# Reordering of the second pipeline's slot body on the Vector and Tensor engines (gate-logit evacuation, attention-probability transposes)

A Trainium2 kernel in raw Bass, reviewed for correctness before it was run.

## The reference

~~~python
import numpy as np
import jax
import jax.numpy as jnp
def _softmax(x, axis=-1):
    return jax.nn.softmax(x, axis=axis)
def _gelu(x):
    return jax.nn.gelu(x, approximate=True)
def _silu(x):
    return jax.nn.silu(x)
def _sigmoid(x):
    return jax.nn.sigmoid(x)
def _layernorm(x, axis=-1, eps=1e-05):
    m = jnp.mean(x, axis=axis, keepdims=True)
    v = jnp.var(x, axis=axis, keepdims=True)
    return (x - m) / jnp.sqrt(v + eps)
def _scatter_add(tgt, idx, src, axis=0):
    return tgt.at[idx].add(src)
def _segment_sum(src, seg, n):
    return jax.ops.segment_sum(src, seg, n)
kernel_name = 'mk_xattn_ffn_d1_seqx_r8_f9d2fc'
def setup_inputs(seed: int=0):
    np.random.seed(seed)
    _w = jnp.asarray
    def _rec_inputs():
        import jax
        import jax.numpy as jnp
        _rk = jax.random.key(seed)
        x = 0.002226 + 0.9996 * jax.random.normal(jax.random.fold_in(_rk, 1), (64, 64, 128), jnp.float32)
        _lenS = 64 - jax.random.randint(jax.random.fold_in(_rk, 7), (64,), 0, max(1, 64 // 4) + 1, jnp.int32)
        _lenS2 = 64 - jax.random.randint(jax.random.fold_in(_rk, 8), (64,), 0, max(1, 64 // 4) + 1, jnp.int32)
        _ctx_1024P = jax.random.normal(jax.random.fold_in(_rk, 11), (64, 16, 128), jnp.float32)
        _ctx_1024c = jax.random.dirichlet(jax.random.fold_in(_rk, 511), 0.3 * jnp.ones((16,), jnp.float32), (64, 64))
        _ctx_1024t = jnp.einsum('bsk,bkd->bsd', _ctx_1024c, _ctx_1024P)
        _ctx_1024t = _ctx_1024t * jax.lax.rsqrt(jnp.mean(jnp.square(_ctx_1024t)) + 1e-12) * 0.953939
        ctx_1024 = -7.10856e-05 + 0.999911 * (_ctx_1024t + 0.3 * jax.random.normal(jax.random.fold_in(_rk, 611), (64, 64, 128), jnp.float32))
        return (x, ctx_1024)
    x, ctx_1024 = _rec_inputs()
    def _L0_xattn_setup():
        import jax, jax.numpy as jnp
        import numpy as np
        DIM = 128
        HEAD_DIM = 64
        NUM_HEADS = 8
        INNER = HEAD_DIM * NUM_HEADS
        ROT_DIM = HEAD_DIM
        ROPE_BASE = 10000.0
        EPS = 1e-05
        def layer_norm(x, g, b):
            mu = jnp.mean(x, axis=-1, keepdims=True)
            var = jnp.var(x, axis=-1, keepdims=True)
            return (x - mu) * jax.lax.rsqrt(var + EPS) * g + b
        def rope_rotate_k(k):
            n = k.shape[1]
            half = ROT_DIM // 2
            inv_freq = 1.0 / ROPE_BASE ** (jnp.arange(0, ROT_DIM, 2, dtype=jnp.float32) / ROT_DIM)
            theta = jnp.arange(n, dtype=jnp.float32)[:, None] * inv_freq[None, :]
            angles = jnp.concatenate([theta, theta], axis=-1)
            cos = jnp.cos(angles)[None, :, None, :].astype(k.dtype)
            sin = jnp.sin(angles)[None, :, None, :].astype(k.dtype)
            k_rope, k_pass = (k[..., :ROT_DIM], k[..., ROT_DIM:])
            neg_half = jnp.concatenate([-k_rope[..., half:], k_rope[..., :half]], axis=-1)
            k_rope = k_rope * cos + neg_half * sin
            return jnp.concatenate([k_rope, k_pass], axis=-1)
        key = jax.random.key(seed)
        ks = jax.random.split(key, 5)
        b, n, m = (8, 1024, 64)
        s = 1.0 / np.sqrt(DIM)
        return {'x': jax.random.normal(ks[0], (b, n, DIM), jnp.float32), 'latents': jax.random.normal(ks[1], (b, m, DIM), jnp.float32), 'gamma_x': jnp.ones((DIM,), jnp.float32), 'beta_x': jnp.zeros((DIM,), jnp.float32), 'gamma_l': jnp.ones((DIM,), jnp.float32), 'beta_l': jnp.zeros((DIM,), jnp.float32), 'Wq': jax.random.normal(ks[2], (DIM, INNER), jnp.float32) * s, 'Wkv': jax.random.normal(ks[3], (DIM, 2 * INNER), jnp.float32) * s, 'Wo': jax.random.normal(ks[4], (INNER, DIM), jnp.float32) * (1.0 / np.sqrt(INNER))}
    _L0_xattn_all = _L0_xattn_setup()
    _L0_xattn_in = {k: v for k, v in _L0_xattn_all.items() if k in ('gamma_x', 'beta_x', 'gamma_l', 'beta_l', 'Wq', 'Wkv', 'Wo')}
    del _L0_xattn_all
    def _L0_ffn_setup():
        import jax, jax.numpy as jnp
        import numpy as np
        B, S, H, NH, E, F = (4, 128, 128, 16, 8, 512)
        D = H // NH
        EPS = 1e-05
        def _layernorm(x, g, b):
            mu = jnp.mean(x, axis=-1, keepdims=True)
            var = jnp.var(x, axis=-1, keepdims=True)
            return (x - mu) * jax.lax.rsqrt(var + EPS) * g + b
        key = jax.random.key(seed)
        ks = jax.random.split(key, 16)
        s = 0.02
        return {'x': jax.random.normal(ks[0], (B, S, H), jnp.float32), 'ln1_g': jnp.ones((H,), jnp.float32), 'ln1_b': jnp.zeros((H,), jnp.float32), 'ln2_g': jnp.ones((H,), jnp.float32), 'ln2_b': jnp.zeros((H,), jnp.float32), 'wq': jax.random.normal(ks[1], (H, H), jnp.float32) * s, 'bq': jnp.zeros((H,), jnp.float32), 'wk': jax.random.normal(ks[2], (H, H), jnp.float32) * s, 'bk': jnp.zeros((H,), jnp.float32), 'wv': jax.random.normal(ks[3], (H, H), jnp.float32) * s, 'bv': jnp.zeros((H,), jnp.float32), 'wo': jax.random.normal(ks[4], (H, H), jnp.float32) * s, 'bo': jnp.zeros((H,), jnp.float32), 'gate_w': jax.random.normal(ks[5], (H, E), jnp.float32) * s, 'gate_b': jnp.zeros((E,), jnp.float32), 'w1': jax.random.normal(ks[6], (E, H, F), jnp.float32) * s, 'b1': jnp.zeros((E, F), jnp.float32), 'w2': jax.random.normal(ks[7], (E, F, H), jnp.float32) * s, 'b2': jnp.zeros((E, H), jnp.float32)}
    _L0_ffn_all = _L0_ffn_setup()
    _L0_ffn_in = {k: v for k, v in _L0_ffn_all.items() if k in ('ln1_g', 'ln1_b', 'ln2_g', 'ln2_b', 'wq', 'bq', 'wk', 'bk', 'wv', 'bv', 'wo', 'bo', 'gate_w', 'gate_b', 'w1', 'b1', 'w2', 'b2')}
    del _L0_ffn_all
    return {'x': x, 'ctx_1024': ctx_1024, 'L0_xattn_gamma_x': _L0_xattn_in['gamma_x'], 'L0_xattn_beta_x': _L0_xattn_in['beta_x'], 'L0_xattn_gamma_l': _L0_xattn_in['gamma_l'], 'L0_xattn_beta_l': _L0_xattn_in['beta_l'], 'L0_xattn_Wq': _L0_xattn_in['Wq'], 'L0_xattn_Wkv': _L0_xattn_in['Wkv'], 'L0_xattn_Wo': _L0_xattn_in['Wo'], 'L0_ffn_ln1_g': _L0_ffn_in['ln1_g'], 'L0_ffn_ln1_b': _L0_ffn_in['ln1_b'], 'L0_ffn_ln2_g': _L0_ffn_in['ln2_g'], 'L0_ffn_ln2_b': _L0_ffn_in['ln2_b'], 'L0_ffn_wq': _L0_ffn_in['wq'], 'L0_ffn_bq': _L0_ffn_in['bq'], 'L0_ffn_wk': _L0_ffn_in['wk'], 'L0_ffn_bk': _L0_ffn_in['bk'], 'L0_ffn_wv': _L0_ffn_in['wv'], 'L0_ffn_bv': _L0_ffn_in['bv'], 'L0_ffn_wo': _L0_ffn_in['wo'], 'L0_ffn_bo': _L0_ffn_in['bo'], 'L0_ffn_gate_w': _L0_ffn_in['gate_w'], 'L0_ffn_gate_b': _L0_ffn_in['gate_b'], 'L0_ffn_w1': _L0_ffn_in['w1'], 'L0_ffn_b1': _L0_ffn_in['b1'], 'L0_ffn_w2': _L0_ffn_in['w2'], 'L0_ffn_b2': _L0_ffn_in['b2']}
def reference(x, ctx_1024, L0_xattn_gamma_x, L0_xattn_beta_x, L0_xattn_gamma_l, L0_xattn_beta_l, L0_xattn_Wq, L0_xattn_Wkv, L0_xattn_Wo, L0_ffn_ln1_g, L0_ffn_ln1_b, L0_ffn_ln2_g, L0_ffn_ln2_b, L0_ffn_wq, L0_ffn_bq, L0_ffn_wk, L0_ffn_bk, L0_ffn_wv, L0_ffn_bv, L0_ffn_wo, L0_ffn_bo, L0_ffn_gate_w, L0_ffn_gate_b, L0_ffn_w1, L0_ffn_b1, L0_ffn_w2, L0_ffn_b2):
    import jax
    import jax.numpy as jnp
    def _L0_xattn_ref(x, latents, gamma_x, beta_x, gamma_l, beta_l, Wq, Wkv, Wo):
        import jax, jax.numpy as jnp
        import numpy as np
        DIM = 128
        HEAD_DIM = 64
        NUM_HEADS = 8
        INNER = HEAD_DIM * NUM_HEADS
        ROT_DIM = HEAD_DIM
        ROPE_BASE = 10000.0
        EPS = 1e-05
        def layer_norm(x, g, b):
            mu = jnp.mean(x, axis=-1, keepdims=True)
            var = jnp.var(x, axis=-1, keepdims=True)
            return (x - mu) * jax.lax.rsqrt(var + EPS) * g + b
        def rope_rotate_k(k):
            n = k.shape[1]
            half = ROT_DIM // 2
            inv_freq = 1.0 / ROPE_BASE ** (jnp.arange(0, ROT_DIM, 2, dtype=jnp.float32) / ROT_DIM)
            theta = jnp.arange(n, dtype=jnp.float32)[:, None] * inv_freq[None, :]
            angles = jnp.concatenate([theta, theta], axis=-1)
            cos = jnp.cos(angles)[None, :, None, :].astype(k.dtype)
            sin = jnp.sin(angles)[None, :, None, :].astype(k.dtype)
            k_rope, k_pass = (k[..., :ROT_DIM], k[..., ROT_DIM:])
            neg_half = jnp.concatenate([-k_rope[..., half:], k_rope[..., :half]], axis=-1)
            k_rope = k_rope * cos + neg_half * sin
            return jnp.concatenate([k_rope, k_pass], axis=-1)
        b, n, _ = x.shape
        m = latents.shape[1]
        h, d = (NUM_HEADS, HEAD_DIM)
        scale = d ** (-0.5)
        xn = layer_norm(x, gamma_x, beta_x)
        ln = layer_norm(latents, gamma_l, beta_l)
        q = (ln @ Wq).reshape(b, m, h, d)
        kv_x = xn @ Wkv
        k_x, v_x = (kv_x[..., :INNER], kv_x[..., INNER:])
        kv_l = ln @ Wkv
        k_l, v_l = (kv_l[..., :INNER], kv_l[..., INNER:])
        k_x = k_x.reshape(b, n, h, d)
        v_x = v_x.reshape(b, n, h, d)
        k_x = rope_rotate_k(k_x)
        q = jnp.transpose(q, (0, 2, 1, 3)) * scale
        k_x = jnp.transpose(k_x, (0, 2, 1, 3))
        v_x = jnp.transpose(v_x, (0, 2, 1, 3))
        k_l = jnp.transpose(k_l.reshape(b, m, h, d), (0, 2, 1, 3))
        v_l = jnp.transpose(v_l.reshape(b, m, h, d), (0, 2, 1, 3))
        k = jnp.concatenate([k_x, k_l], axis=2)
        v = jnp.concatenate([v_x, v_l], axis=2)
        sim = jnp.einsum('bhid,bhjd->bhij', q, k)
        attn = jax.nn.softmax(sim, axis=-1)
        out = jnp.einsum('bhij,bhjd->bhid', attn, v)
        out = jnp.transpose(out, (0, 2, 1, 3)).reshape(b, m, INNER)
        return out @ Wo
    def _L0_ffn_ref(x, ln1_g, ln1_b, ln2_g, ln2_b, wq, bq, wk, bk, wv, bv, wo, bo, gate_w, gate_b, w1, b1, w2, b2):
        import jax, jax.numpy as jnp
        import numpy as np
        B, S, H, NH, E, F = (4, 128, 128, 16, 8, 512)
        D = H // NH
        EPS = 1e-05
        def _layernorm(x, g, b):
            mu = jnp.mean(x, axis=-1, keepdims=True)
            var = jnp.var(x, axis=-1, keepdims=True)
            return (x - mu) * jax.lax.rsqrt(var + EPS) * g + b
        b, s, h = x.shape
        hn = _layernorm(x, ln1_g, ln1_b)
        q = (hn @ wq + bq).reshape(b, s, NH, D).transpose(0, 2, 1, 3)
        k = (hn @ wk + bk).reshape(b, s, NH, D).transpose(0, 2, 1, 3)
        v = (hn @ wv + bv).reshape(b, s, NH, D).transpose(0, 2, 1, 3)
        scores = jnp.einsum('bhqd,bhkd->bhqk', q, k) / jnp.sqrt(jnp.float32(D))
        attn = jax.nn.softmax(scores, axis=-1)
        o = jnp.einsum('bhqk,bhkd->bhqd', attn, v)
        o = o.transpose(0, 2, 1, 3).reshape(b, s, h)
        x = x + (o @ wo + bo)
        hn2 = _layernorm(x, ln2_g, ln2_b).reshape(-1, h)
        logits = hn2 @ gate_w + gate_b
        idx = jnp.argmax(logits, axis=-1)
        mid = jax.nn.relu(jnp.einsum('th,ehf->etf', hn2, w1) + b1[:, None, :])
        y = jnp.einsum('etf,efh->eth', mid, w2) + b2[:, None, :]
        moe = y[idx, jnp.arange(hn2.shape[0])]
        return x + moe.reshape(b, s, h)
    x = x + _L0_xattn_ref(ctx_1024, _layernorm(x, axis=-1), L0_xattn_gamma_x, L0_xattn_beta_x, L0_xattn_gamma_l, L0_xattn_beta_l, L0_xattn_Wq, L0_xattn_Wkv, L0_xattn_Wo)
    x = x + _L0_ffn_ref(_layernorm(x, axis=-1), L0_ffn_ln1_g, L0_ffn_ln1_b, L0_ffn_ln2_g, L0_ffn_ln2_b, L0_ffn_wq, L0_ffn_bq, L0_ffn_wk, L0_ffn_bk, L0_ffn_wv, L0_ffn_bv, L0_ffn_wo, L0_ffn_bo, L0_ffn_gate_w, L0_ffn_gate_b, L0_ffn_w1, L0_ffn_b1, L0_ffn_w2, L0_ffn_b2)
    return x
_drawn_inputs = setup_inputs
def setup_inputs(seed=0):
    import zlib
    import numpy as np
    out = dict(_drawn_inputs(seed))
    spreads = {'L0_xattn_gamma_x': (1.0, 0.2),
     'L0_xattn_beta_x': (0.0, 0.1),
     'L0_xattn_gamma_l': (1.0, 0.2),
     'L0_xattn_beta_l': (0.0, 0.1),
     'L0_ffn_ln1_g': (1.0, 0.6),
     'L0_ffn_ln1_b': (0.0, 0.8),
     'L0_ffn_ln2_g': (1.0, 0.2),
     'L0_ffn_ln2_b': (0.0, 0.406),
     'L0_ffn_bq': (0.0, 0.8),
     'L0_ffn_bk': (0.0, 0.8),
     'L0_ffn_bv': (0.0, 0.464),
     'L0_ffn_bo': (0.0, 0.1),
     'L0_ffn_gate_b': (0.0, 0.1),
     'L0_ffn_b1': (0.0, 0.542),
     'L0_ffn_b2': (0.0, 0.1)}
    factors = {'L0_ffn_wq': 8.0, 'L0_ffn_wk': 8.0, 'L0_ffn_wv': 4.866, 'L0_ffn_wo': 3.183}
    for name, (base, spread) in spreads.items():
        noise = np.random.default_rng([zlib.crc32(name.encode()), seed]).standard_normal(out[name].shape)
        drawn = base * np.exp(spread * noise) if base else spread * noise
        out[name] = jnp.asarray(drawn.astype(out[name].dtype))
    for name, factor in factors.items():
        out[name] = (out[name] * factor).astype(out[name].dtype)
    return out
~~~

## The kernel before

This version passed the check below.

Parts that the change does not touch are left out, as marked.

~~~python
from contextlib import ExitStack
import numpy as np
import concourse.bass as bass
from concourse import mybir
F32 = mybir.dt.float32
I32 = mybir.dt.int32
U32 = mybir.dt.uint32
ALU = mybir.AluOpType
ACT = mybir.ActivationFunctionType
AX = mybir.AxisListType
P = 128
B, S, D = 64, 64, 128
XH, XD = 8, 64
PAIRS = XH // 2
FH, FD = 16, 8
QUADS = 4
E, F = 8, 512
FC = F // P
EPS = 1e-5
TILES = B // 2
GB = 4
GROUPS = B // GB
UN = 8
ITER = B // UN
N = B * S
BLOCKS = N // P + E - 1
ROW = 2 * D + 1
NOWHERE = float(1 << 20)
VW = 34
C_ID, C_COS, C_SIN, C_TRI, C_HH = 0, 128, 192, 256, 384
C_E8, C_BLK, C_TOK, C_LNM, C_LNA = 388, 396, 396 + BLOCKS, 397 + BLOCKS, 398 + BLOCKS
C_W = 399 + BLOCKS
R_GX, R_BX, R_GL, R_BL, R_BO, R_G2, R_B2, R_GATE, R_MB2 = 0, 1, 2, 3, 4, 5, 6, 7, 8
R_N = 8 + E
K_G1, K_B1, K_BQ, K_BK, K_BV0, K_BV1, K_G2, K_B2, K_MB1 = range(9)
K_N = K_MB1 + E * FC
# ... lines 37 to 54 left out
def build(nc, kv_rows, x_tiles, consts, rows, cols, proj_w, xo_w, ffn_w, moe_w1, moe_w2, out):
    with ExitStack() as ctx:
        def sb(name, shape, dt=F32):
            return ctx.enter_context(nc.sbuf_tensor(name, shape, dt))
        def psum(name):
            return ctx.enter_context(nc.psum_tensor(name, [P, 512], F32))
        def sem(name):
            return ctx.enter_context(nc.semaphore(name))
# ... lines 63 to 105 left out
        kT = [pw[:, (2 + i) * GB * S:(3 + i) * GB * S] for i in range(2)]
        vb = [sb(f"vb{i}", [P, GB * QUADS * VW]) for i in range(2)]
        df = kvn
        on = [sb(f"on{i}", [P, S]) for i in range(2)]
# ... lines 110 to 134 left out
        NR = 6
# ... lines 136 to 142 left out
        sorted_rows = nc.dram_tensor("sorted_rows", [BLOCKS * P, ROW], F32).ap()
# ... lines 144 to 267 left out
        bS, bPT, bU, bO, bQ, bK, bX = bk[0:2], bk[2], bk[3], bk[4], bk[5], bk[6], bk[7]
        def t_of(i, j, lag):
            return (UN // 2) * i + (j - lag) // 2
        def payx(t, n):
# ... lines 272 to 340 left out
        def _(pool):
# ... lines 342 to 441 left out
            def slot2(i, j):
# ... lines 443 to 445 left out
                if jj == 2 and valid(g + 2, GROUPS):
                    a_bias(g + 2)
                if j % 2 == 1 and valid(t_of(i, j, 5), TILES):
                    b_scale(t_of(i, j, 5), ((j - 5) // 2) % 2)
                if j % 2 == 1 and valid(t_of(i, j, 7), TILES):
                    b_affine(t_of(i, j, 7), ((j - 7) // 2) % 2)
            pool.wait_ge(x1_done, TILES)
            pipeline(pool, slot2, first=2)
# ... lines 454 to 476 left out
        def _(act):
# ... lines 478 to 551 left out
            def oT_copy(s, i, j):
                act.wait_ge(f_onT_psum, s + 1)
                jb = (j - 4) % 4
                if jb % 2 == 0:
                    wait(act, f_wo_psum, t_of(i, j, 4) - 1)
                for h in range(2):
                    last = act.activation(oT[jb // 2][64 * h:64 * h + 64, S * (jb % 2):S * (jb % 2) + S],
# ... lines 559 to 566 left out
            def slot2(i, j):
# ... lines 568 to 574 left out
                if jj == 3 and valid(g + 2, GROUPS):
                    hnT_copy(g + 2, par)
                if j % 2 == 0 and valid(t_of(i, j, 8), TILES):
                    gT_copy(t_of(i, j, 8), ((j - 8) // 2) % 2)
                if jj == 2 and valid(g + 1, GROUPS):
                    v_copy(g + 1, (par + 1) % 2)
# ... lines 581 to 601 left out
        def _(dve):
# ... lines 603 to 651 left out
                dve.reciprocal(rsum[q][:, 0:PAIRS], esum[q][:, 0:PAIRS]).then_inc(recip_done, 1)
            def residual(t):
                dve.wait_ge(o_psum, t + 1)
                if isinstance(t, int) and t == 0:
                    dve.wait_ge(x_in, 16)
                xt = x1[:, bass.ts(t, D)]
                dve.tensor_tensor(xt, bO[:, 0:D], xt, ALU.add).then_inc(x1_done, 1)
            def slot(i, j):
                s, g, jj, par = UN * i + j, 2 * i + j // GB, j % GB, j // GB
                g_half[0] = i + 1
                if valid(s, B):
                    row_max(s, j % 2)
                if valid(s - 1, B):
                    pT_copy(s - 1, (j - 1) % 2)
                if jj == 0 and valid(g, GROUPS):
                    kvu_copy(g, par)
                if jj == 0 and valid(g + 2, GROUPS):
                    ln_stats(g + 2, par)
                if jj == 1 and valid(g + 2, GROUPS):
                    ln_apply(g + 2, par)
                if valid(s, B):
                    recip(s, j % 2)
                if valid(g + 1, GROUPS):
                    rope(GB * (g + 1) + jj, jj)
                if j % 2 == 1 and valid(t_of(i, j, 3), TILES):
                    residual(t_of(i, j, 3))
            pipeline(dve, slot)
            dve.wait_ge(ffn_in, 32)
            dve.wait_ge(x1_done, TILES)
            dve.wait_ge(z_ready, GROUPS)
            def a_stats(g, par):
                wait(dve, a_mv, g)
                apart(dve)
                for b in range(2):
                    last = dve.bn_stats(st6[:, 6 * b:6 * b + 6], x1[:, bass.ds(g * (2 * D) + b * D, D)])
                last.then_inc(a_own, 1)
                dve.wait_ge(a_own, g + 1)
                wait(dve, a_sc, g - 1)
                apart(dve)
                for b in range(2):
                    last = dve.bn_aggr(mv[par][:, 2 * b:2 * b + 2], st6[:, 6 * b:6 * b + 6])
                last.then_inc(a_mv, 1)
            def a_apply(g, par):
                dve.wait_ge(a_sc, g + 1)
                wait(dve, hT_psum, g - 1)
                for b in range(2):
                    xt = x1[:, bass.ds(g * (2 * D) + b * D, D)]
                    dve.tensor_scalar(h2z[par][:, b * D:(b + 1) * D], xt, mv[par][:, 2 * b:2 * b + 1],
                                      sc[par][:, 2 + b:3 + b], ALU.subtract, ALU.mult).then_inc(a_z, 1)
                    dve.tensor_scalar(pay[:, bass.ds(g * (2 * ROW) + (b * ROW + D), D)], xt,
                                      mv[par][:, 2 * b:2 * b + 1], sc[par][:, b:b + 1], ALU.subtract,
                                      ALU.mult).then_inc(a_h, 1)
            def qk_copy(g, par):
                dve.wait_ge(qk_psum, g + 1)
                wait(dve, f_s_psum, GB * (g - 1))
                dve.tensor_scalar(qT[par][:], bk[5][:, 0:GB * S], colv[:, K_BQ:K_BQ + 1], None, ALU.add)
                dve.tensor_scalar(kT[par][:], bk[5][:, GB * S:2 * GB * S], colv[:, K_BK:K_BK + 1], None,
                                  ALU.add).then_inc(qk_done, 1)
            def f_row_max(s, q):
                dve.wait_ge(f_s_psum, s + 1)
                sv = bS[q][:].rearrange("p (a k) -> p a k", a=8)
                wait(dve, f_sub, s - 1)
                dve.tensor_reduce(nmax[q][:], sv, AX.X, ALU.max, negate=True).then_inc(f_max, 1)
                dve.wait_ge(f_max, s + 1)
                wait(dve, f_exp, s - 1)
                dve.tensor_tensor(df[q].rearrange("p (a k) -> p a k", a=8), sv,
                                  nmax[q].rearrange("p (a k) -> p a k", k=1).to_broadcast([P, 8, S]),
                                  ALU.add).then_inc(f_sub, 1)
            def f_norm(s, q):
                dve.wait_ge(f_o_psum, s + 1)
                wait(dve, f_on, s - 1)
                ov = bk[3][:, 0:QUADS * VW].rearrange("p (a w) -> p a w", w=VW)
                rv = rsum[q].rearrange("p (a two) -> p a two", two=2)
                dve.reciprocal(rv, ov[:, :, 32:34]).then_inc(f_rec, 1)
                dve.wait_ge(f_rec, s + 1)
                wait(dve, f_onT_psum, s - 1)
                for h in range(2):
                    pp = slice(64 * h, 64 * h + 64)
                    last = dve.tensor_tensor(
                        on[q][pp, :].rearrange("p (a b d) -> p a b d", a=QUADS, b=2),
                        ov[pp, :, 0:32].rearrange("p a (b h d) -> p a b h d", b=2, h=2)[:, :, :, h, :],
                        rsum[q][pp, :].rearrange("p (a b d) -> p a b d", a=QUADS, d=1)
                        .to_broadcast([64, QUADS, 2, FD]), ALU.mult)
                last.then_inc(f_on, 1)
            def xf_add(t):
                dve.wait_ge(f_wo_psum, t + 1)
                if isinstance(t, int):
                    dve.wait_ge(a_res, t // 2 + 1)
                else:
                    dve.wait_ge(a_res, a_need[0])
                xv = payx(t, 1)[:, 0, :]
                dve.tensor_tensor(xv, bk[7][:, 0:D], xv, ALU.add).then_inc(xf_done, 1)
            a_need = [None]
            def b_stats(t, par):
                dve.wait_ge(xf_done, t + 1)
                wait(dve, b_mv, t)
                apart(dve)
                dve.bn_stats(st6t[:], payx(t, 1)[:, 0, :]).then_inc(b_own, 1)
                dve.wait_ge(b_own, t + 1)
                wait(dve, b_sc, t - 1)
                wait(dve, b_z, t - 1)
                apart(dve)
                dve.bn_aggr(mvt[par][:], st6t[:]).then_inc(b_mv, 1)
            def b_apply(t, par):
                dve.wait_ge(b_sc, t + 1)
                wait(dve, gT_psum, t - 1)
                wait(dve, b_g, t - 1)
                dve.tensor_scalar(hz[par][:], payx(t, 1)[:, 0, :], mvt[par][:, 0:1], sct[par][:, 0:1],
                                  ALU.subtract, ALU.mult).then_inc(b_z, 1)
            def lg_copy(t):
                dve.wait_ge(lg_psum, t + 1)
                dve.tensor_tensor(lg[:, bass.ts(t, E)], bk[7][:, 128:128 + E],
                                  rowb[:, R_GATE * D:R_GATE * D + E], ALU.add).then_inc(lg_done, 1)
            def slot2(i, j):
                s, g, jj, par = UN * i + j, 2 * i + j // GB, j % GB, j // GB
                if valid(s - 4, B):
                    f_norm(s - 4, j % 2)
                if valid(s, B):
                    f_row_max(s, j % 2)
                if j % 2 == 1 and valid(t_of(i, j, 5), TILES):
                    t = t_of(i, j, 5)
                    a_need[0] = 2 * i + (j - 5) // 4 + 1
                    xf_add(t)
                if j % 2 == 0 and valid(t_of(i, j, 6), TILES):
                    b_apply(t_of(i, j, 6), ((j - 6) // 2) % 2)
                if j % 2 == 0 and valid(t_of(i, j, 8), TILES):
                    lg_copy(t_of(i, j, 8))
                if jj == 0 and valid(g + 1, GROUPS):
                    qk_copy(g + 1, (par + 1) % 2)
                if j % 2 == 1 and valid(t_of(i, j, 5), TILES):
                    b_stats(t_of(i, j, 5), ((j - 5) // 2) % 2)
                if jj == 0 and valid(g + 2, GROUPS):
                    a_stats(g + 2, par)
                if jj == 2 and valid(g + 2, GROUPS):
                    a_apply(g + 2, par)
            pipeline(dve, slot2, first=2)
            steps = [0]
            def step(ins):
                steps[0] += 1
                ins.then_inc(route, 1)
                dve.wait_ge(route, steps[0])
            def te(t):
                return t.rearrange("p (t e) -> p t e", e=E)
            def over_e(t):
                return t.rearrange("p (t e) -> p t e", e=1).to_broadcast([P, TILES, E])
            def over_t(t):
                return t.rearrange("p (t e) -> p t e", t=1).to_broadcast([P, TILES, E])
            dve.wait_ge(lg_done, TILES)
            step(dve.tensor_reduce(rmx[:], te(lg[:]), AX.X, ALU.max))
            step(dve.tensor_tensor(te(ra), te(lg[:]), over_e(rmx[:]), ALU.is_ge))
            step(dve.tensor_tensor(te(rb), te(ra), over_t(cst[:, C_E8:C_E8 + E]), ALU.mult))
            step(dve.tensor_reduce(rmx[:], te(rb), AX.X, ALU.min))
            dve.tensor_tensor(te(oh[:]), over_t(cst[:, C_E8:C_E8 + E]), over_e(rmx[:]),
                              ALU.is_equal).then_inc(oh_ready, 1)
            dve.wait_ge(cnt_psum, 1)
            step(dve.tensor_copy(rcnt, bk[1][:, 0:TILES * E]))
            step(dve.tensor_copy(rpre, bk[0][:, 0:TILES * E]))
            src, dst, k = rcnt, ra, 1
            while k < TILES:
                dve.tensor_copy(dst[:, 0:k * E], src[:, 0:k * E])
                step(dve.tensor_tensor(dst[:, k * E:], src[:, k * E:], src[:, 0:(TILES - k) * E], ALU.add))
                src, dst, k = dst, (rb if dst is ra else ra), 2 * k
            total = src[:, (TILES - 1) * E:TILES * E]
            step(dve.tensor_scalar(sm8[0][:], total, float(P - 1), None, ALU.add))
            step(dve.tensor_copy(i8[0][:], sm8[0][:]))
            step(dve.tensor_scalar(i8[1][:], i8[0][:], 7, None, ALU.arith_shift_right))
            step(dve.tensor_copy(sm8[1][:], i8[1][:]))
            a, b, k = sm8[1], sm8[2], 1
            while k < E:
                dve.tensor_copy(b[:, 0:k], a[:, 0:k])
                step(dve.tensor_tensor(b[:, k:E], a[:, k:E], a[:, 0:E - k], ALU.add))
                a, b, k = b, (sm8[3] if b is sm8[2] else sm8[2]), 2 * k
            step(dve.tensor_tensor(sm8[4][:], a[:], sm8[1][:], ALU.subtract))
            step(dve.tensor_scalar(sm8[5][:], sm8[4][:], float(P), None, ALU.mult))
            step(dve.tensor_tensor(dst, src, rcnt, ALU.subtract))
            step(dve.tensor_tensor(rpre, rpre, dst, ALU.add))
            step(dve.tensor_tensor(te(rpre), te(rpre), over_t(sm8[5][:]), ALU.add))
            step(dve.tensor_tensor(rpre, rpre, oh[:], ALU.mult))
            step(dve.tensor_reduce(posf[:], te(rpre), AX.X, ALU.add))
            dve.tensor_copy(pos[:], posf[:]).then_inc(pos_ready, 1)
            step(dve.tensor_tensor(cmpb.rearrange("p (n e) -> p n e", e=E),
                                   sm8[4].rearrange("p (n e) -> p n e", n=1).to_broadcast([P, BLOCKS, E]),
                                   cst[:, C_BLK:C_BLK + BLOCKS].rearrange("p (n e) -> p n e", e=1)
                                   .to_broadcast([P, BLOCKS, E]), ALU.is_le))
            step(dve.tensor_reduce(eidf[:], cmpb.rearrange("p (n e) -> p n e", e=E), AX.X, ALU.add))
            step(dve.tensor_scalar(eidf[:], eidf[:], -1.0, None, ALU.add))
            dve.tensor_copy(eid[:], eidf[:]).then_inc(eid_ready, 1)
            dve.wait_ge(eid_ready, 1)
            def hT_copy(n, q):
                dve.wait_ge(m_hT_psum, n + 1)
                wait(dve, m_1_psum, n - 1)
                dve.tensor_copy(hT[q], bk[0][:, 0:P]).then_inc(m_hT, 1)
            def relu_half(n, q, e):
                dve.wait_ge(m_T_psum, n + 1)
                wait(dve, m_2_psum, n - 1)
                for c in (2, 3):
                    last = dve.tensor_scalar(mT[q][:, c * P:(c + 1) * P], bk[4][:, (c - 2) * P:(c - 1) * P],
                                             colv[:, bass.ds(e * FC + (K_MB1 + c), 1)], 0.0, ALU.add, ALU.max)
                last.then_inc(m_T_dve, 1)
            def result(n, q, r, e):
                dve.wait_ge(m_2_psum, n + 1)
                wait(dve, m_y, n - 1)
                dve.tensor_tensor(yb[q], bk[5 + q][:, 0:D], rowb[:, bass.ds(e * D + R_MB2 * D, D)],
                                  ALU.add).then_inc(m_yb, 1)
                dve.wait_ge(m_yb, n + 1)
                sent = n // 2 if isinstance(n, int) else n_half[0]
                wait(dve, out_sent[q], 16 * sent)
                dve.tensor_copy(ids[q][:], hr[r][:, 2 * D:ROW]).then_inc(m_ids, 1)
                dve.tensor_tensor(ys[q], yb[q], hr[r][:, D:2 * D], ALU.add).then_inc(m_y, 1)
            n_half = [None]
            def slot3(n, k):
                e1 = expert(dve, n - 1) if valid(n - 1, BLOCKS) else None
                e2 = expert(dve, n - 2) if valid(n - 2, BLOCKS) else None
                if valid(n - 2, BLOCKS):
                    result(n - 2, k % 2, (k - 2) % NR, e2)
                if valid(n + 1, BLOCKS):
                    hT_copy(n + 1, (k + 1) % 2)
                if valid(n - 1, BLOCKS):
                    relu_half(n - 1, (k - 1) % 2, e1)
            for n in range(-2, NR):
                slot3(n, n % NR)
            with dve.Fori(1, (BLOCKS - 1) // NR) as i:
                for k in range(NR):
                    n_half[0] = 3 * i + (k - 2) // 2
                    slot3(NR * i + k, k)
            for n in range(NR * ((BLOCKS - 1) // NR), BLOCKS + 4):
                slot3(n, n % NR)
        @block.tensor
        def _(pe):
            pe.wait_ge(consts_in, 16)
            pe.wait_ge(weights_in, 32)
            for p in range(PAIRS):
                last = pe.transpose(bS[0][:, p * P:(p + 1) * P], wv[:, p * P:(p + 1) * P], ident)
            last.then_inc(wvT_ready, 1)
            pe.wait_ge(wvT_copied, 1)
            for h in range(2):
                for p in range(PAIRS):
                    last = pe.matmul(bk[1 + h][:, p * D:(p + 1) * D], wvT[64 * h:64 * h + 64, p * P:(p + 1) * P],
                                     xo[64 * h:64 * h + 64, p * D:(p + 1) * D], start=True, stop=True)
                last.then_inc(wvo_ready, 1)
            pe.wait_ge(wvo_copied, 2)
            def kv_transposes(g, par):
                pe.wait_ge(kvn_ready, g + 1)
                wait(pe, kvT_ready, g)
                for b in range(GB):
                    last = pe.transpose(bX[:, b * P:(b + 1) * P], group(kvn[par], b), ident)
                last.then_inc(kvT_psum, 1)
            def project(n, g, par, p):
                if p == 0:
                    pe.wait_ge(kvT_ready, g + 1)
                kv = kvT[par].rearrange("p (b k) -> p b k", b=GB)
                wait(pe, qkl_done, n)
                half = GB * S
                w = slice(p * P, (p + 1) * P)
                pe.matmul(bQ[:, 0:half], wq[:, w], kv[:, :, S:2 * S], start=True, stop=True)
                pe.matmul(bQ[:, half:2 * half], wk[:, w], kv[:, :, S:2 * S], start=True, stop=True).then_inc(qkl_psum, 1)
                wait(pe, rope_mul, n)
                pe.matmul(bK[:, 0:half], wk[:, w], kv[:, :, 0:S], start=True, stop=True)
                pe.matmul(bK[:, half:2 * half], wks[:, w], kv[:, :, 0:S], start=True, stop=True).then_inc(kxr_psum, 1)
            def scores(s, g, par, b, q):
                if b == 0:
                    pe.wait_ge(qkl_done, GB * (g + 1))
                    pe.wait_ge(rope_done, GB * (g + 1))
                wait(pe, exp_done, s - 1)
                for p in range(PAIRS):
                    last = pe.matmul(bS[q][:, p * P:(p + 1) * P], qbd[par][p][:, b * P:(b + 1) * P],
                                     kk[par][p][:, b * P:(b + 1) * P], start=True, stop=True)
                last.then_inc(s_psum, 1)
            def p_transposes(s, q):
                pe.wait_ge(p_norm, s + 1)
                wait(pe, pT_done, s)
                for p in range(PAIRS):
                    last = pe.transpose(bPT[:, p * P:(p + 1) * P], pr[q][:, p * P:(p + 1) * P], ident)
                last.then_inc(pT_psum, 1)
            def values(s, g, par, b, q):
                pe.wait_ge(pT_done, s + 1)
                pe.wait_ge(kvu_ready, g + 1)
                wait(pe, u_done, s)
                pe.matmul(bU[:], group(kvu[par], b), prT[q][:], start=True, stop=True).then_inc(u_psum, 1)
            def outputs(t, q):
                pe.wait_ge(u_done, 2 * t + 2)
                wait(pe, x1_done, t)
                for h in range(XH):
                    col = ((h % 2) * PAIRS + h // 2) * D
                    last = pe.matmul(bO[:, 0:D], uT[q][:, h * P:(h + 1) * P], wvo[:, col:col + D],
                                     start=(h == 0), stop=(h == XH - 1))
                last.then_inc(o_psum, 1)
            def slot(i, j):
                s, g, jj, par = UN * i + j, 2 * i + j // GB, j % GB, j // GB
                if valid(s, B):
                    scores(s, g, par, jj, j % 2)
                if valid(s - 1, B):
                    p_transposes(s - 1, (j - 1) % 2)
                if valid(g + 1, GROUPS):
                    project(GB * (g + 1) + jj, g + 1, (par + 1) % 2, jj)
                if valid(s - 1, B):
                    gp = g if jj else g - 1
                    values(s - 1, gp, par if jj else (par + 1) % 2, (jj - 1) % GB, (j - 1) % 2)
                if j % 2 == 1 and valid(t_of(i, j, 3), TILES):
                    outputs(t_of(i, j, 3), ((j - 3) // 2) % 2)
                if jj == 3 and valid(g + 2, GROUPS):
                    kv_transposes(g + 2, par)
            pipeline(pe, slot)
            pe.wait_ge(ffn_in, 32)
            pe.wait_ge(x1_done, TILES)
            pe.wait_ge(u_done, B)
            pe.wait_ge(zeros_set, 6)
            def h_transposes(g, par):
                pe.wait_ge(a_z, 2 * g + 2)
                wait(pe, hnT_ready, g)
                for b in range(2):
                    last = pe.transpose(bk[4][:, b * P:(b + 1) * P], h2z[par][:, b * D:(b + 1) * D], ident)
                last.then_inc(hT_psum, 1)
            def qk(g, par):
                pe.wait_ge(hnT_ready, g + 1)
                wait(pe, qk_done, g)
                pe.matmul(bk[5][:, 0:GB * S], fwq, hnT[par], start=True, stop=True)
                pe.matmul(bk[5][:, GB * S:2 * GB * S], fwk, hnT[par], start=True, stop=True).then_inc(qk_psum, 1)
            def v(g, par):
                wait(pe, v_done, g)
                for b in range(2):
                    last = pe.matmul(bk[6][:, b * P:(b + 1) * P], hnT[par][:, b * P:(b + 1) * P], fwv,
                                     start=True, stop=True)
                last.then_inc(v_psum, 1)
            def f_scores_wait(s, i, par, b):
                if b == 0:
                    pe.wait_ge(qh_in[par], 16 * FH * (i + 1))
                wait(pe, f_sub, s - 1)
            def f_scores_quad(s, par, b, q, a):
                for k in range(2):
                    n = b * FH + 4 * a + 2 * k
                    last = pe.matmul(bS[q][:, (2 * a + k) * S:(2 * a + k + 1) * S], qh[par][:, n * S:(n + 2) * S],
                                     kT[par][:, b * S:(b + 1) * S], start=True, stop=True)
                if a == QUADS - 1:
                    last.then_inc(f_s_psum, 1)
            def f_transposes_wait(s):
                pe.wait_ge(f_exp, s + 1)
                wait(pe, f_pT_done, s)
            def f_transpose(s, q, a):
                last = pe.transpose(bk[2][:, a * P:(a + 1) * P], pr[q][:, a * P:(a + 1) * P], ident)
                if a == QUADS - 1:
                    last.then_inc(f_pT_psum, 1)
            def f_values_wait(s, g):
                pe.wait_ge(f_pT_done, s + 1)
                pe.wait_ge(v_done, g + 1)
                wait(pe, f_on, s)
                wait(pe, f_oT_done, s)
            def f_values(s, par, b, q, a):
                n = b * QUADS + a
                last = pe.matmul(bk[3][:, a * VW:(a + 1) * VW], prT[q][:, a * P:(a + 1) * P],
                                 vb[par][:, n * VW:(n + 1) * VW], start=True, stop=True)
                if a == QUADS - 1:
                    last.then_inc(f_o_psum, 1)
            def on_transpose(s, q):
                pe.wait_ge(f_on, s + 1)
                wait(pe, f_oT_done, s)
                apart(pe)
                pe.transpose(bk[3][0:64, 256:384], on[q][:], ident).then_inc(f_onT_psum, 1)
            def wo(t, q):
                pe.wait_ge(f_oT_done, 2 * t + 2)
                wait(pe, xf_done, t)
                wait(pe, lg_done, t - 1)
                pe.matmul(bk[7][:, 0:D], oT[q][:], fwo, start=True, stop=True).then_inc(f_wo_psum, 1)
            def g_transpose(t, q):
                pe.wait_ge(b_z, t + 1)
                if valid(t + 1, TILES):
                    pe.wait_ge(xf_done, t + 2)
                else:
                    pe.wait_ge(lg_done, t)
                wait(pe, gT_done, t)
                pe.transpose(bk[7][:, 256:384], hz[q][:], ident).then_inc(gT_psum, 1)
            def gate(t, q):
                pe.wait_ge(gT_done, t + 1)
                wait(pe, lg_done, t)
                pe.matmul(bk[7][:, 128:128 + E], gT[q][:], gatew, start=True, stop=True).then_inc(lg_psum, 1)
            def slot2(i, j):
                s, g, jj, par = UN * i + j, 2 * i + j // GB, j % GB, j // GB
                if valid(s, B):
                    f_scores_wait(s, i, par, jj)
                old = jj < 3
                for a in range(QUADS):
                    if valid(s, B):
                        f_scores_quad(s, par, jj, j % 2, a)
                    if a == 0 and valid(s - 2, B):
                        f_transposes_wait(s - 2)
                    if valid(s - 2, B):
                        f_transpose(s - 2, j % 2, a)
                    if a == 1 and valid(s - 4, B):
                        on_transpose(s - 4, j % 2)
                    if a == 2 and j % 2 == 0 and valid(t_of(i, j, 8), TILES):
                        g_transpose(t_of(i, j, 8), ((j - 8) // 2) % 2)
                if jj == 0 and valid(g + 1, GROUPS):
                    qk(g + 1, (par + 1) % 2)
                    v(g + 1, (par + 1) % 2)
                if jj == 3 and valid(g + 2, GROUPS):
                    h_transposes(g + 2, par)
                if valid(s - 3, B):
                    f_values_wait(s - 3, g - 1 if old else g)
                    for a in range(QUADS):
                        f_values(s - 3, (par + old) % 2, (jj - 3) % GB, (j - 3) % 2, a)
                if j % 2 == 0 and valid(t_of(i, j, 8), TILES):
                    gate(t_of(i, j, 8), ((j - 8) // 2) % 2)
                if j % 2 == 1 and valid(t_of(i, j, 5), TILES):
                    wo(t_of(i, j, 5), ((j - 5) // 2) % 2)
            pipeline(pe, slot2, first=2)
            pe.wait_ge(oh_ready, 1)
            pe.matmul(bk[0][:, 0:TILES * E], cst[:, C_TRI:C_TRI + P], oh[:], start=True, stop=True)
            pe.wait_ge(ones128_set, 1)
            pe.matmul(bk[1][:, 0:TILES * E], ones128[:], oh[:], start=True, stop=True).then_inc(cnt_psum, 1)
            pe.wait_ge(moe_in, 32)
            pe.wait_ge(eid_ready, 1)
            def rows_transpose(n, r):
                pe.wait_ge(hr_in[r], 16 * turn(n))
                wait(pe, m_hT, n)
                pe.transpose(bk[0][:, 0:P], hr[r][:, 0:D], ident).then_inc(m_hT_psum, 1)
            def turn(n):
                return n // NR + 1 if isinstance(n, int) else n_turn[0]
            n_turn = [None]
            def layer1(n, q, e):
                pe.wait_ge(m_hT, n + 1)
                wait(pe, m_mid, n - 1)
                pe.matmul(bk[1 + q][:], hT[q], w1s[:, bass.ds(e * F, F)], start=True, stop=True).then_inc(m_1_psum, 1)
            def mid_transposes(n, q):
                pe.wait_ge(m_mid, n + 1)
                wait(pe, m_T_act, n)
                wait(pe, m_T_dve, n)
                for c in range(FC):
                    last = pe.transpose(bk[3 + c // 2][:, (c % 2) * P:(c % 2 + 1) * P], mid[q][:, c * P:(c + 1) * P], ident)
                last.then_inc(m_T_psum, 1)
            def layer2(n, q, e):
                pe.wait_ge(m_T_act, n + 1)
                pe.wait_ge(m_T_dve, n + 1)
                wait(pe, m_yb, n - 1)
                for c in range(FC):
                    last = pe.matmul(bk[5 + q][:, 0:D], mT[q][:, c * P:(c + 1) * P],
                                     w2s[:, bass.ds(e * (FC * D) + c * D, D)], start=(c == 0), stop=(c == FC - 1))
                last.then_inc(m_2_psum, 1)
            def slot3(n, k):
                e0 = expert(pe, n) if valid(n, BLOCKS) else None
                e1 = expert(pe, n - 1) if valid(n - 1, BLOCKS) else None
                if valid(n + 1, BLOCKS):
                    rows_transpose(n + 1, (k + 1) % NR)
                if valid(n - 1, BLOCKS):
                    mid_transposes(n - 1, (k - 1) % 2)
                if valid(n, BLOCKS):
                    layer1(n, k % 2, e0)
                if valid(n - 1, BLOCKS):
                    layer2(n - 1, (k - 1) % 2, e1)
            for n in range(-2, NR):
                slot3(n, n % NR)
            with pe.Fori(1, (BLOCKS - 1) // NR) as i:
                for k in range(NR):
                    n_turn[0] = i + (k + 1) // NR + 1
                    slot3(NR * i + k, k)
            for n in range(NR * ((BLOCKS - 1) // NR), BLOCKS + 4):
                slot3(n, n % NR)
def kernel(x, ctx_1024, L0_xattn_gamma_x, L0_xattn_beta_x, L0_xattn_gamma_l, L0_xattn_beta_l, L0_xattn_Wq,
           L0_xattn_Wkv, L0_xattn_Wo, L0_ffn_ln1_g, L0_ffn_ln1_b, L0_ffn_ln2_g, L0_ffn_ln2_b, L0_ffn_wq, L0_ffn_bq,
           L0_ffn_wk, L0_ffn_bk, L0_ffn_wv, L0_ffn_bv, L0_ffn_wo, L0_ffn_bo, L0_ffn_gate_w, L0_ffn_gate_b,
           L0_ffn_w1, L0_ffn_b1, L0_ffn_w2, L0_ffn_b2):
    import concourse.bacc as bacc
    from concourse.bass_utils import run_bass_kernel_spmd
    a = np.asarray
    xs, cs = a(x), a(ctx_1024)
    kv_rows = np.concatenate([cs, xs], axis=1).transpose(1, 0, 2).reshape(P, B * D)
    x_tiles = xs.reshape(TILES, P, D).transpose(1, 0, 2).reshape(P, TILES * D)
    wkv = a(L0_xattn_Wkv)
    wk, wv = wkv[:, :512], wkv[:, 512:]
    wks = wk.reshape(D, XH, 2, XD // 2)[:, :, ::-1, :].reshape(D, 512)
    proj_w = np.concatenate([a(L0_xattn_Wq), wk, wks, wv], axis=1)
    xo_w = a(L0_xattn_Wo).reshape(PAIRS, P, D).transpose(1, 0, 2).reshape(P, PAIRS * D)
    gate_row = np.zeros(D, np.float32)
    gate_row[:E] = a(L0_ffn_gate_b)
    rows = np.concatenate([a(L0_xattn_gamma_x), a(L0_xattn_beta_x), a(L0_xattn_gamma_l), a(L0_xattn_beta_l),
                           a(L0_ffn_bo), a(L0_ffn_ln2_g), a(L0_ffn_ln2_b), gate_row, a(L0_ffn_b2).reshape(-1)])
    bv = a(L0_ffn_bv).reshape(FH // 2, 2, FD).transpose(1, 0, 2).reshape(2, 64)
    b1 = a(L0_ffn_b1).reshape(E * FC, P)
    cols = np.stack([a(L0_ffn_ln1_g), a(L0_ffn_ln1_b), a(L0_ffn_bq), a(L0_ffn_bk), bv.reshape(-1),
                     bv[::-1].reshape(-1), a(L0_ffn_ln2_g), a(L0_ffn_ln2_b)] + [b1[n] for n in range(E * FC)], axis=1)
    fwo = a(L0_ffn_wo).reshape(FH // 2, 2, FD, D).transpose(1, 0, 2, 3).reshape(P, D)
    ffn_w = np.concatenate([a(L0_ffn_wq), a(L0_ffn_wk), a(L0_ffn_wv), fwo, a(L0_ffn_gate_w)], axis=1)
    moe_w1 = a(L0_ffn_w1).transpose(1, 0, 2).reshape(P, E * F)
    moe_w2 = a(L0_ffn_w2).reshape(E, FC, P, D).transpose(2, 0, 1, 3).reshape(P, E * FC * D)
    arrays = {"kv_rows": kv_rows, "x_tiles": x_tiles, "consts": shape_constants(), "rows": rows, "cols": cols,
              "proj_w": proj_w, "xo_w": xo_w, "ffn_w": ffn_w, "moe_w1": moe_w1, "moe_w2": moe_w2}
    arrays = {k: np.ascontiguousarray(v) for k, v in arrays.items()}
    nc = bacc.Bacc("TRN2", target_bir_lowering=False, num_devices=1)
    args = {k: nc.dram_tensor(k, v.shape, F32, kind="ExternalInput").ap() for k, v in arrays.items()}
    out = nc.dram_tensor("out", [N, D], F32, kind="ExternalOutput").ap()
    build(nc, out=out, **args)
    r = run_bass_kernel_spmd(nc, [arrays], core_ids=[0])
    return r.results[0]["out"].reshape(B, S, D)
~~~

## The change

The change shortens stalls in the FFN attention pipeline at the slots where a new group starts. On the Vector engine the gate-logit copy moves to the end of the slot, so the Q/K copy and the layer-norm statistics need not wait for the gate matmul. On the Tensor engine, in slots with `jj == 0`, the four probability transposes move behind the whole set of score matmuls, so scores, the output transpose and the gate transpose can issue before the exponentials they do not need.

~~~diff
--- before.py
+++ after.py
@@ -773,18 +773,18 @@
                     a_need[0] = 2 * i + (j - 5) // 4 + 1
                     xf_add(t)
                 if j % 2 == 0 and valid(t_of(i, j, 6), TILES):
                     b_apply(t_of(i, j, 6), ((j - 6) // 2) % 2)
-                if j % 2 == 0 and valid(t_of(i, j, 8), TILES):
-                    lg_copy(t_of(i, j, 8))
                 if jj == 0 and valid(g + 1, GROUPS):
                     qk_copy(g + 1, (par + 1) % 2)
                 if j % 2 == 1 and valid(t_of(i, j, 5), TILES):
                     b_stats(t_of(i, j, 5), ((j - 5) // 2) % 2)
                 if jj == 0 and valid(g + 2, GROUPS):
                     a_stats(g + 2, par)
                 if jj == 2 and valid(g + 2, GROUPS):
                     a_apply(g + 2, par)
+                if j % 2 == 0 and valid(t_of(i, j, 8), TILES):
+                    lg_copy(t_of(i, j, 8))
             pipeline(dve, slot2, first=2)
             steps = [0]
             def step(ins):
                 steps[0] += 1
@@ -1031,16 +1031,20 @@
                 old = jj < 3
                 for a in range(QUADS):
                     if valid(s, B):
                         f_scores_quad(s, par, jj, j % 2, a)
-                    if a == 0 and valid(s - 2, B):
-                        f_transposes_wait(s - 2)
-                    if valid(s - 2, B):
+                    if jj > 0 and valid(s - 2, B):
+                        if a == 0:
+                            f_transposes_wait(s - 2)
                         f_transpose(s - 2, j % 2, a)
                     if a == 1 and valid(s - 4, B):
                         on_transpose(s - 4, j % 2)
                     if a == 2 and j % 2 == 0 and valid(t_of(i, j, 8), TILES):
                         g_transpose(t_of(i, j, 8), ((j - 8) // 2) % 2)
+                if jj == 0 and valid(s - 2, B):
+                    f_transposes_wait(s - 2)
+                    for a in range(QUADS):
+                        f_transpose(s - 2, j % 2, a)
                 if jj == 0 and valid(g + 1, GROUPS):
                     qk(g + 1, (par + 1) % 2)
                     v(g + 1, (par + 1) % 2)
                 if jj == 3 and valid(g + 2, GROUPS):
~~~

## The check

The check is the build for the chip, then a run in the instruction-level simulator with its race detector on. The run must end, and the outputs must be finite and agree with the reference within bounds. The ways it can end:

A. it passes
B. a data race: two accesses to the same memory (SBUF, PSUM or DRAM) that nothing orders, a PSUM bank conflict among them
C. a semaphore race: a wait that different increments can meet, or an increment or clear that is not ordered with a wait and can change what the wait sees
D. deadlock or hang: instructions wait on each other for ever, whether the build finds the cycle, the simulator stops, or the run times out
E. NaN or inf turns up in an output or on the way
F. wrong values: finite, but they differ from the reference by more than the check allows
G. a read of memory that was never written or still holds another tile's data, or an access out of bounds
H. the build refuses the kernel: no space, an operand or instruction that the hardware rules do not allow, or a check of the builder such as low-precision accumulation
I. the chip stops the program with an error

## The review, before the run

Notation: `s = 8i + j`. On even `s`, `lg_copy`, `gate` and `g_transpose` handle `t = (s-8)/2`. On odd `s`, `wo` and `xf_add` handle `(s-5)/2`.

**Bank 7, the place deserving the least trust.** PE writes it with `wo` (0:128), `gate` (128:136) and `g_transpose` (256:384). DVE reads it in `xf_add` and `lg_copy`, ACT in `gT_copy`. A later `lg_copy` must still precede the next PE write.
- After `gate(t)` in slot s, the next PE write is `wo(t+2)` in slot s+1. It has `wait(pe, lg_done, t - 1)`, which with t+2 is `lg_done >= t+1`, so `lg_copy(t)` is complete.
- `g_transpose(t+1)` in slot s+2 waits `xf_done >= t+3`. `xf_add(t+2)` is in DVE slot s+1, still behind `lg_copy(t)` at the end of slot s. PE has also already passed `wo(t+2)`.
- The last tile, t = 31 in slot 70, waits `lg_done >= 31`, met by `lg_copy(30)` in slot 68.
- `gate(t)` waits `gT_done >= t+1`, so ACT has left the bank before DVE reads logits. The next `gT_copy` needs a `g_transpose` that is ordered after `lg_copy`.

**Did anything lean on `lg_copy` as a barrier?** Three DVE steps now run without first seeing `gate(t)`.
- `qk_copy(g+1)` has `qk_psum >= g+2` for bank 5. `f_s_psum >= 4g` covers the old scores that read the same `kT` and the DMA that read `qT`.
- `a_stats(g+2)` is guarded by `a_mv`, `a_own` and `a_sc`. None comes from the gate.
- `a_apply(g+2)` has `a_sc >= g+3`, and `hT_psum >= g+1` frees `h2z[par]`.

**PE: work no longer behind `f_transposes_wait`** (`f_exp >= s-1`, `f_pT_done >= s-2`).
- Score quads 1 to 3 write the same bank as quad 0, which always ran before that wait. `f_sub >= s-1` and `qh_in` cover them.
- `on_transpose(s-4)` waits `f_on >= s-3` (DVE has read bank 3 and written `on`) and `f_oT_done >= s-4` (ACT has read the previous transpose).
- `g_transpose` has its own waits, as above.

**Bank 2, `pr`, `prT`.** The moved transposes keep both waits, so `pr[q]` is written and bank 2 is drained. `f_pT_psum` still fires on the `a == 3` transpose, already the last PE instruction of the loop. It implies at least what it did before. `f_s_psum` never implied all four transposes, since the fourth followed the last quad. A reuse of `pr` therefore could not rest on that signal.

**Counts.** Each valid `s-2` still gets exactly four transposes and one increment, through `jj > 0` or `jj == 0`. `lg_copy` still increments once per tile, so `dve.wait_ge(lg_done, TILES)` is met. The conditions use the Python integer `jj`, so the dynamic loop and the peeled slots agree.

**Deadlock, a `jj == 0` slot.**
- `on_transpose(s-4)` needs DVE `f_norm(s-4)`, first in the slot, fed by `f_values(s-4)` from PE slot s-1.
- `g_transpose` needs `b_apply` from slot s-2 and `xf_add` from s-1.
- The transposes need `exp(s-2)` and the copy of s-3, neither of which needs a later PE instruction of this slot.
- `qk(g+1)` needs `hnT_ready` from slot s-1 and `qk_done` from s-4, so DVE reaches `lg_copy`.
- `gate` needs ACT's `gT_copy`, whose inputs PE has already issued.
- In `jj == 2`, `a_apply` waits on `a_sc` and on an old `hT_psum`. Neither depends on this slot's `lg_copy`.
- `lg_done` is next consumed by `wo` in slot s+1.

The tail with `s >= 64` is the same without scores. The ACT and Pool bodies are partly hidden, but slot indices close every wait for any ACT order that worked before.

**Values.** Operands, shapes and dtypes are unchanged. Every matmul of the second pipeline uses `start=True, stop=True`, so the Trainium skill's PSUM rule that a first matmul clears a whole bank's written-bits harms no open accumulation. `lg` is read only in routing, after all 32 copies.

Chances: A 92%, B 3%, C 1%, D 2%, E 0.3%, F 0.7%, G 0.4%, H 0.4%, I 0.2%.

Forecast: A

## The result

The version passed the check.

## Which parts matter

Each of these was run through the same check:

- the change without its part at lines 777 to 778 (from `if j % 2 == 0 and valid(t_of(i, j, 8), TILES):`) of the kernel before: failed with a data race ("RaceCondition: Single-core race (core 0) / WRITE(lg) without proper synchronization with prior op WRITE(lg) which is DVE instruction #662, but this WRITE is only synchronized with DVE instructions through #660. / Prior Instruction I-3290 : DVE TensorTensor wait:S[lg_psum]>=2 out=[dt.float32@lg_set+8:[[256, 128], [1, 8]]] in=[dt.float32@bank7_set+128:[[512, 128], [1, 8]], dt.float32@rowb_set+896:[[2048, 128], [1, 8]]] op=AluOpType.add  update:S[lg_done]++1")
- the change without its part at lines 1035 to 1037 (from `if a == 0 and valid(s - 2, B):`) of the kernel before: failed with a data race ("PsumBankConflict: PSUM bank conflict (core 0): Activation READ(bank2) and the earlier PE WRITE(bank2) both use PSUM bank 2, partitions 0-31, and nothing orders them: the earlier instruction is PE instruction #1239 and engine Activation is only synchronized with PE instructions through #1235. Two engines may not access one 2048-byte PSUM bank within the same 32-partition quadrant at the same time, reads included and whether or not their bytes overlap (here partitions 0-127 on PE and 0-127 on Activation): the bank is one single-ported RAM per partition and")
- the change without its part at lines 1043 to 1043 (from `if jj == 0 and valid(g + 1, GROUPS):`) of the kernel before: deadlocked ("DeadlockException: Deadlock detected! / simulate(): machine quiescent with 17 timeline(s) still parked — deadlock: /   core 0 I-1824: parked on SemWait { wait: SyncWait { sync_type: semaphore, id: 163, ant_name: Some("f_pT_psum"), wait_mode: sem_ge_imm, wait_value: Some(3), wait_reg: None }, receive_overhead_ns: 4 }")

## Why

The change moves work without adding or dropping any. It holds because each moved piece appears exactly once in each slot that is due for it, still behind its own waits, and before the first consumer in code order that needs it.

**Probability transposes, bank 2.** The loop now runs them under `if jj > 0 and valid(s - 2, B):`. The new block after the loop runs them under `if jj == 0 and valid(s - 2, B):`. The two conditions exclude each other and together cover every valid `s - 2`. Two runs show what happens when either half is missing.
- With the old unconditional form kept, `jj == 0` slots transposed the same sample twice. The second set's waits, `f_exp` and `f_pT_done`, are already met by then, so nothing holds it back while the copy of the first set reads the bank. The tool reported "Activation READ(bank2) and the earlier PE WRITE(bank2)" with nothing ordering them.
- With the new block left out, the first affected slot is s = 4, since s = 0 has no valid `s - 2`. Samples 0 and 1 are transposed in slots 2 and 3, and sample 2 never is. `f_pT_psum` stops at 2, which matches the parked wait with `wait_value: Some(3)`. By the printed code, PE can get no further than slot 5, where the wait before the transposes of sample 3 needs `f_pT_done` at 3. That count needs the copy of sample 2, which needs the missing increment.

**Gate logits, `lg` and bank 7.** `lg_copy` must run once per tile. The run that kept the old call beside the new one failed with a race of WRITE(lg) against WRITE(lg). The prior instruction waited `lg_psum` >= 2 and wrote at `lg_set+8`, so it was tile 1, which belongs to s = 10, a `jj == 2` slot. Between the two calls there, DVE has only `a_apply`, and none of its waits covers the first `lg_copy`. The doubled `lg_done` increments would also have made PE's waits on that count too weak.

Moving the single call to the end of the slot is safe because the next PE write to bank 7 after `gate(t)`, for t up to 29, is `wo(t+2)` in slot s+1. Its `wait(pe, lg_done, t - 1)` then asks for t+1, that is, `lg_copy(t)` complete. For t = 30 the next write is `g_transpose(31)`, which waits for `lg_done` at 31, and the printed PE code writes the bank no more after `gate(31)`. On DVE, `lg_copy(t)` still precedes `xf_add(t+2)`, which is in slot s+1 and waits for that same `wo`. Had the copy slipped past `xf_add(t+2)`, PE would wait on `lg_done` while DVE waited on `f_wo_psum`: a deadlock (not run).

**Steps that now run earlier.** `qk_copy`, `a_stats` and `a_apply` no longer follow the gate matmul through `lg_copy`. `qk_copy` carries `qk_psum` and `f_s_psum`, `a_stats` carries `a_mv`, `a_own` and `a_sc`, and `a_apply` carries `a_sc` and `hT_psum`. On PE, `on_transpose` and `g_transpose` keep their own waits, and score quads 1 to 3 follow quad 0 into the same bank. The passing run agrees with this.

**Not settled.** The runs do not test the bank 7 chain by weakening one of its waits. No run leaves out the new `lg_copy` call. Most of the ACT and Pool bodies are left out, so their side rests on the pass. Whether the reordering saves any time is not shown.

## On a chip

The simulator pass shows that the race detector found no unordered accesses and that the values are within the check's bounds, but nothing shown says whether the stalls on a chip get shorter. On bank 2 and bank 7 a missed ordering would be serious there: the Trainium skill's PSUM page says that two engines in one bank and quadrant at once raise an error and mostly give wrong data.

## The review in hindsight

The forecast was right. Two steps decided it. The first was the count: "Each valid `s-2` still gets exactly four transposes and one increment, through `jj > 0` or `jj == 0`", and one `lg_done` increment per tile. The three runs with a part left out break exactly these counts, twice by doubling work and once by dropping it.

The second was the trace of bank 7 to its next writer, `wo(t+2)` in slot s+1, and to the matching `xf_add(t+2)`, still behind `lg_copy(t)` on DVE. That closed both the race and the deadlock for the later copy. The review also asked which steps had used `lg_copy` as an accidental barrier, and answered with the waits each step carries.

It named bank 7 as the place of least trust. The runs bear on bank 2 and on `lg` instead, so that ranking is neither confirmed nor refuted.

## What to carry to other kernels

When a piece of a pipelined slot is moved, check that what stays in the old place and what is inserted in the new one have conditions that exclude each other and together cover every trip that is due. Run twice, it can race with its own first run or with the reader of that run's output, because its waits are already met; left out, the counting semaphore runs one short and a waiter can park. Then find the next instruction that reuses the moved piece's buffer or bank and confirm that it is still ordered after the moved piece, and that on the moved piece's engine nothing placed ahead of it needs that later instruction.
